# A change to a kernel

A Trainium2 kernel in raw Bass for eight cores. Each change is traced through the code before it is run; then its result is given, and at the end why.

## The inputs

From the reference program:

~~~python
kernel_name = 'mk_seq_postln_d1_jaxref_1024_683f3a'
def setup_inputs(seed: int = 0):
    np.random.seed(seed)
    _w = jnp.asarray
    def _L0_attn_setup():
        import jax, jax.numpy as jnp
        import numpy as np
        DIM = 1024
        NUM_HEADS = 16
        NUM_KV_HEADS = 2
        HEAD_DIM = DIM // NUM_HEADS
        REPEATS = NUM_HEADS // NUM_KV_HEADS
        WINDOW = 256
        HALF = WINDOW // 2
        BATCH, SEQ = (2, 2048)
        key = jax.random.key(seed)
        ks = jax.random.split(key, 9)
        sc = 1.0 / np.sqrt(DIM)
        return {'x': jax.random.normal(ks[0], (BATCH, SEQ, DIM), jnp.float32), 'Wq': jax.random.normal(ks[1], (DIM, NUM_HEADS * HEAD_DIM), jnp.float32) * sc, 'bq': jax.random.normal(ks[2], (NUM_HEADS * HEAD_DIM,), jnp.float32) * 0.01, 'Wk': jax.random.normal(ks[3], (DIM, NUM_KV_HEADS * HEAD_DIM), jnp.float32) * sc, 'bk': jax.random.normal(ks[4], (NUM_KV_HEADS * HEAD_DIM,), jnp.float32) * 0.01, 'Wv': jax.random.normal(ks[5], (DIM, NUM_KV_HEADS * HEAD_DIM), jnp.float32) * sc, 'bv': jax.random.normal(ks[6], (NUM_KV_HEADS * HEAD_DIM,), jnp.float32) * 0.01, 'Wo': jax.random.normal(ks[7], (DIM, DIM), jnp.float32) * sc, 'bo': jax.random.normal(ks[8], (DIM,), jnp.float32) * 0.01}
    _L0_attn_in = _L0_attn_setup()
    def _L0_ffn_setup():
        import jax, jax.numpy as jnp
        import numpy as np
        DIM = 1024
        def _reference_tuple_inner(x, W_r, W_k, W_v, mu_r, mu_k):
            B, T, C = x.shape
            x_prev = jnp.concatenate([jnp.zeros((B, 1, C), x.dtype), x[:, :-1, :]], axis=1)
            xr = mu_r * x + (1.0 - mu_r) * x_prev
            xk = mu_k * x + (1.0 - mu_k) * x_prev
            r = jax.nn.sigmoid(jnp.einsum('btc,dc->btd', xr, W_r))
            k = jnp.einsum('btc,dc->btd', xk, W_k)
            k_act = jnp.square(jax.nn.relu(k))
            out = r * jnp.einsum('btc,dc->btd', k_act, W_v)
            new_state = x[:, -1, :]
            return (out, new_state)
        key = jax.random.key(seed)
        ks = jax.random.split(key, 6)
        B, T, C = (8, 2048, DIM)
        x = jax.random.normal(ks[0], (B, T, C), dtype=jnp.float32)
        s = 1.0 / np.sqrt(C)
        W_r = jax.random.uniform(ks[1], (C, C), jnp.float32, -s, s)
        W_k = jax.random.uniform(ks[2], (C, C), jnp.float32, -s, s)
        W_v = jax.random.uniform(ks[3], (C, C), jnp.float32, -s, s)
        mu_r = jax.random.uniform(ks[4], (C,), jnp.float32)
        mu_k = jax.random.uniform(ks[5], (C,), jnp.float32)
        return {'x': x, 'W_r': W_r, 'W_k': W_k, 'W_v': W_v, 'mu_r': mu_r, 'mu_k': mu_k}
    _L0_ffn_in = _L0_ffn_setup()
    _d = {
        "L0_attn_x": _L0_attn_in["x"],
        "L0_attn_Wq": _L0_attn_in["Wq"],
        "L0_attn_bq": _L0_attn_in["bq"],
        "L0_attn_Wk": _L0_attn_in["Wk"],
        "L0_attn_bk": _L0_attn_in["bk"],
        "L0_attn_Wv": _L0_attn_in["Wv"],
        "L0_attn_bv": _L0_attn_in["bv"],
        "L0_attn_Wo": _L0_attn_in["Wo"],
        "L0_attn_bo": _L0_attn_in["bo"],
        "L0_ffn_W_r": _L0_ffn_in["W_r"],
        "L0_ffn_W_k": _L0_ffn_in["W_k"],
        "L0_ffn_W_v": _L0_ffn_in["W_v"],
        "L0_ffn_mu_r": _L0_ffn_in["mu_r"],
        "L0_ffn_mu_k": _L0_ffn_in["mu_k"],
    }
    _x0 = _d["L0_attn_x"]
    _d["L0_attn_x"] = jax.random.normal(jax.random.fold_in(jax.random.key(seed), 1), (4, 4096, 1024), dtype=_x0.dtype)
    del _x0
    return _d
~~~

## The kernel

This version passes the check below.

~~~python
import numpy as np
import concourse.bass as bass
import concourse.mybir as mybir
from concourse.bass_utils import run_bass_kernel_spmd
from contextlib import ExitStack
F32 = mybir.dt.float32
BF16 = mybir.dt.bfloat16
AF = mybir.ActivationFunctionType
ALU = mybir.AluOpType
D = 1024
KC = 8
B_ = 4
S = 4096
T = 2048
NT = 17
NB = 33
NKEY = 19
XC = 192 + T + 128
NP = 4 * NB
NH = 8
F0 = 54
FP = 14
NSLOT = F0 + FP * NH + 6
BIG = 1.0e30
XW = (512, 512, 512, 512, 320)
QLO = (128, 0, 0, 0, 0)
QHI = (512, 512, 512, 512, 192)
GSLOT = (None, 4, 20, 32, 44)
BT = 18
def plan_units():
    units, slot_units = [], {n: [] for n in range(-1, NSLOT)}
    def put(n, u):
        slot_units[n].append(len(units))
        units.append(u)
    put(-1, ("K", 0, 0))
    for dc in range(3):
        put(-1, ("q", 0, dc))
    todo = {0: [("q", 0, 3), ("q", 0, 4)], 1: [("q", 0, 5), ("q", 0, 6)], 2: [("q", 0, 7), ("V", 0, 0)]}
    todo.update({3: [("W", 0, 0)], 4: [("W", 0, 1)]})
    for g in range(1, 5):
        free = [n for n in range(GSLOT[g], NSLOT) if n not in (15, 16, 18, 19)]
        us = [("K", g, 0), ("V", g, 0), ("W", g, 0), ("W", g, 1)] + [("q", g, dc) for dc in range(8)]
        for n, u in zip(free, us):
            todo.setdefault(n, []).append(u)
    ffn = [("k", j) for j in range(4)] + [(a, t, nh) for a in "rv" for t in range(2) for nh in range(2)]
    for n in range(NSLOT):
        for u in todo.get(n, ()):
            put(n, u)
        tau, i = divmod(n - 10, 8)
        if 1 <= tau < NT and i in (0, 1):
            put(n, ("o", tau, i))
        if n in (15, 16):
            put(n, ("o", 0, n - 15))
        b, i = divmod(n - 2, 4)
        if 0 <= b < BT and n > 2:
            if n == 3:
                put(n, ("T", 0, 0))
            put(n, ("Tt"[i % 2], b, i // 2))
        h, f = divmod(n - F0, FP)
        if 0 <= h < NH and f < 12:
            u = ffn[f]
            put(n, ("k", h, u[1]) if u[0] == "k" else (u[0], 2 * h + u[1], u[2]))
    return units, slot_units
UNITS, SLOT = plan_units()
INDEX = {u: k for k, u in enumerate(UNITS)}
def plan_rows():
    used, sq1, y, sq2, fin = set(), [], [], [], []
    def place(n):
        while n in used and n < NP:
            n += 1
        used.add(n)
        return n
    tau = r = 0
    while tau < NT or r < 2 * NH:
        first = 17 if tau == 0 else 8 * tau + 12
        second = F0 + FP * (r // 2) + 11 + 2 * (r % 2)
        if r == 2 * NH or (tau < NT and first <= second):
            sq1.append(place(first))
            y.append(place(sq1[-1] + 2))
            tau += 1
        else:
            sq2.append(place(second))
            fin.append(place(sq2[-1] + 2))
            r += 1
    return sq1, y, sq2, fin
SQ1, YOUT, SQ2, FIN = plan_rows()
def plan_y():
    slots = {}
    for tau in range(NT):
        h = max(tau - 1, 0) // 2
        free = F0 + FP * (h - 1) - 9 if h >= 1 else 0
        slots.setdefault(max(YOUT[tau] + 1, free), []).append(tau)
    return slots
YT = plan_y()
BY_ACT = "KVqkrT"
ACT_COUNT, DVE_COUNT = [], []
for _u in UNITS:
    ACT_COUNT.append((ACT_COUNT[-1] if ACT_COUNT else 0) + (_u[0] in BY_ACT))
    DVE_COUNT.append((DVE_COUNT[-1] if DVE_COUNT else 0) + (_u[0] not in BY_ACT))
def build_nc():
    nc = bass.Bass("TRN2", target_bir_lowering=False)
    st = ExitStack()
    def dram(name, shape, kind="ExternalInput"):
        return nc.dram_tensor(name, shape, F32, kind=kind)
    def sb(name, shape, dt=BF16):
        return st.enter_context(nc.sbuf_tensor(name, shape, dt))
    def sem(name):
        return st.enter_context(nc.semaphore(name))
    xt_in = [dram("xt%d" % g, [4, 128, 2, XW[g]]) for g in range(5)]
    xres = dram("xres", [NT * 128, D])
    wq_in = dram("wq", [4, 128, KC, 256])
    wk_in = dram("wk", [128, KC, 128])
    wv_in = dram("wv", [128, KC, 128])
    wo_in = dram("wo", [KC, 128, D])
    wr_in = dram("wr", [KC, 128, D])
    wkf_in = dram("wkf", [KC, 128, D])
    wvf_in = dram("wvf", [KC, 128, D])
    cols_in = dram("cols", [128, 32])
    bo_in = dram("bo", [128, D])
    mask_in = dram("mask", [128, 2, 64])
    ident_in = dram("ident", [128, 256])
    out = dram("out", [T, D], "ExternalOutput")
    bufx = sb("bufx", [128, 2, KC, 512])
    bufq = sb("bufq", [128, KC, D])
    w16k = sb("w16k", [128, KC, 128])
    w16v = sb("w16v", [128, KC, 128])
    w16o = sb("w16o", [128, KC, D])
    w16r = sb("w16r", [128, KC, D])
    w16kf = sb("w16kf", [128, KC, D])
    w16vf = sb("w16vf", [128, KC, D])
    qy = sb("qy", [128, NT, 8, 128])
    k16 = sb("k16", [128, XC])
    vt = sb("vt", [128, 64 + XC + 64])
    v16 = sb("v16", [128, 2, NKEY, 128])
    p16 = sb("p16", [128, 2, 2, 2, 2, 320])
    pt = sb("pt", [128, 2, 2, 2, 5, 128])
    ao = sb("ao", [128, 2, 8, 128])
    zx = sb("zx", [128, 2, D], F32)
    yT = sb("yT", [128, 2, KC, 272])
    zb = sb("zb", [128, 2, D], F32)
    junk = sb("junk", [128, D])
    mask = sb("mask_s", [128, 2, 64])
    ident = sb("ident_s", [128, 256])
    cols = sb("cols_s", [128, 32], F32)
    bkm = sb("bkm", [128, 4], F32)
    nmax = sb("nmax", [128, 4, 2], F32)
    sall = sb("sall", [128, 2, 8], F32)
    rall = sb("rall", [128, 2, 8], F32)
    st1 = sb("st1", [128, 2, 12], F32)
    st2 = sb("st2", [128, 2, 12], F32)
    mhalf = sb("mhalf", [128, 1], F32)
    psc = st.enter_context(nc.psum_tensor("psc", [128, 4, 512], F32))
    po = st.enter_context(nc.psum_tensor("po", [128, 512], F32))
    pm = st.enter_context(nc.psum_tensor("pm", [128, 3, 512], F32))
    pm16 = pm[:, :, :].bitcast(BF16)
    xt = bufx
    krelu = vt[:, 0:1024].rearrange("p (a b) -> p a b", b=512)
    wq = [bufq[:, 2 * j:2 * j + 2, :].rearrange("p a (b c) -> p (a b) c", c=256) for j in range(4)]
    rows64, eye = ident[:, 0:128], ident[:, 128:256]
    qb = qy[:, :, :, :].rearrange("p t a b -> p (t a b)").rearrange("p (s a b) -> p s a b", a=8, b=64)
    xr = [bufx[:, 1 - h, 0:4, :].rearrange("p a (b c) -> p (a b) c", c=256) for h in range(2)]
    xk = [bufx[:, 1 - h, 4:8, :].rearrange("p a (b c) -> p (a b) c", c=256) for h in range(2)]
    kact = [bufq[:, 2 * h:2 * h + 2, :].rearrange("p a (b c) -> p (a b) c", c=256) for h in range(2)]
    th = [bufq[:, 4 + 2 * h:6 + 2 * h, :].bitcast(F32).rearrange("p a b -> p (a b)") for h in range(2)]
    bq_s, bk_s, bv_s = cols[:, 0:8], cols[:, 8:9], cols[:, 9:10]
    m_lo, m_hi = cols[:, 10:11], cols[:, 11:12]
    mur_s, muk_s = cols[:, 12:20], cols[:, 20:28]
    d_cols, d_mask, d_ident = sem("d_cols"), sem("d_mask"), sem("d_ident")
    d_bo = [sem("d_bo%d" % j) for j in range(2)]
    d_wk, d_wv, d_wo = sem("d_wk"), sem("d_wv"), sem("d_wo")
    d_wr, d_wkf, d_wvf = sem("d_wr"), sem("d_wkf"), sem("d_wvf")
    d_wq = [sem("d_wq%d" % j) for j in range(4)]
    d_xt = [sem("d_xt%d" % g) for g in range(5)]
    d_xres = [sem("d_xres%d" % j) for j in range(2)]
    d_out = [sem("d_out%d" % j) for j in range(2)]
    d_pt = [[sem("d_pt%d%d" % (r, j)) for j in range(2)] for r in range(2)]
    d_yT = [sem("d_yT%d" % j) for j in range(2)]
    s_qk, s_mm, s_av, s_lo = sem("s_qk"), sem("s_mm"), sem("s_av"), sem("s_lo")
    s_cst, s_mx, s_rc, s_nm = sem("s_cst"), sem("s_mx"), sem("s_rc"), sem("s_nm")
    s_ed, s_z2, s_pc, s_d, s_xk = sem("s_ed"), sem("s_z2"), sem("s_pc"), sem("s_d"), sem("s_xk")
    s_ka, s_xr = sem("s_ka"), sem("s_xr")
    s_ex, s_ea, s_ao, s_sq1 = sem("s_ex"), sem("s_ea"), sem("s_ao"), sem("s_sq1")
    s_y, s_sq2, s_o = sem("s_y"), sem("s_sq2"), sem("s_o")
    s_p, s_ln1, s_ln2 = sem("s_p"), sem("s_ln1"), sem("s_ln2")
    def key_group(b):
        return min((64 * b + 319) // 512, 4)
    def value_group(b):
        return min((b // 2 + 2 + b % 2) // 4, 4)
    def tensor(e):
        def qk(n):
            b, j = divmod(n, 4)
            if j == 0:
                e.wait_ge(s_ea, ACT_COUNT[INDEX[("K", key_group(b), 0)]])
            if b % 8 == 6 or b == 0:
                e.wait_ge(s_ea, ACT_COUNT[INDEX[("q", (b + 2) // 8, 2 * j + 1)]])
            if n >= 2:
                e.wait_ge(s_ex, n - 1)
            for g in range(2):
                e.matmul(psc[:, 2 * (n % 2) + g, 0:320],
                         qb[64 * g:64 * g + 64, b + 1, 2 * j:2 * j + 2, :],
                         k16[64 * g:64 * g + 64, 64 * b:64 * b + 320],
                         start=True, stop=False)
            for g in range(2):
                edges = psc[:, 2 * (n % 2) + g, 0:320].rearrange("p (c w) -> p c w", w=64)[:, 0:5:4, :]
                mm = e.matmul(edges, rows64[64 * g:64 * g + 64, :], mask[64 * g:64 * g + 64, :, :],
                              start=False, stop=True)
            mm.then_inc(s_qk, 1)
        def unit(u):
            kind, a, b = UNITS[u]
            bank = u % 3
            if u >= 3:
                if UNITS[u - 3][0] in BY_ACT:
                    e.wait_ge(s_ea, ACT_COUNT[u - 3])
                else:
                    e.wait_ge(s_ed, DVE_COUNT[u - 3])
            if kind in "Tt":
                g = "Tt".index(kind)
                if kind == "T":
                    e.wait_ge(s_nm, 2 * a + b + 1)
                src = p16[:, a % 2, b, g, :, :].rearrange("p s w -> p (s w)")
                for c in range(5):
                    mm = e.transpose(pm16[:, bank, 128 * c:128 * c + 128], src[:, 128 * c:128 * c + 128], eye)
            elif kind == "W":
                e.wait_ge(s_ea, ACT_COUNT[INDEX[("V", a, 0)]])
                if a == 0:
                    e.wait_ge(s_cst, 1)
                for c in range(-(-XW[a] // 128)):
                    lo = 512 * a + 64 - 64 * b + 128 * c
                    mm = e.transpose(pm16[:, bank, 128 * c:128 * c + 128], vt[:, lo:lo + 128], eye)
            elif kind in "KV":
                w, w_sem = (w16k, d_wk) if kind == "K" else (w16v, d_wv)
                if kind == "K":
                    e.wait_ge(d_xt[a], 64)
                if a == 0:
                    e.wait_ge(w_sem, 16)
                for kc in range(KC):
                    mm = e.matmul(pm[:, bank, 0:XW[a]], w[:, kc, :], xt[:, a % 2, kc, 0:XW[a]],
                                  start=(kc == 0), stop=(kc == KC - 1))
            elif kind == "q":
                if a == 0 and b % 2 == 0:
                    e.wait_ge(d_wq[b // 2], 16)
                for kc in range(KC):
                    mm = e.matmul(pm[:, bank, 0:QHI[a] - QLO[a]],
                                  wq[b // 2][:, kc, 128 * (b % 2):128 * (b % 2) + 128],
                                  xt[:, a % 2, kc, QLO[a]:QHI[a]],
                                  start=(kc == 0), stop=(kc == KC - 1))
            elif kind == "o":
                if b == 0:
                    e.wait_ge(s_ao, 2 * a + 1)
                if a == 0 and b == 0:
                    e.wait_ge(s_cst, 1)
                if a == 0 and b == 0:
                    e.wait_ge(d_wo, 128)
                for kc in range(KC):
                    mm = e.matmul(pm[:, bank, :], ao[:, a % 2, kc, :], w16o[:, kc, 512 * b:512 * b + 512],
                                  start=(kc == 0), stop=(kc == KC - 1))
            elif kind == "k":
                if b == 0:
                    e.wait_ge(s_xk, 8 * a + 8)
                if a == 0 and b == 0:
                    e.wait_ge(d_wkf, 128)
                for j in range(2):
                    dc = 2 * b + j
                    for kc in range(KC):
                        mm = e.matmul(pm[:, bank, 256 * j:256 * j + 256],
                                      w16kf[:, kc, 128 * dc:128 * dc + 128],
                                      xk[a % 2][:, kc, :],
                                      start=(kc == 0), stop=(kc == KC - 1))
            elif kind == "r":
                if a % 2 == 0 and b == 0:
                    e.wait_ge(s_xr, 8 * (a // 2) + 8)
                if a == 0 and b == 0:
                    e.wait_ge(d_wr, 128)
                for kc in range(KC):
                    mm = e.matmul(pm[:, bank, :],
                                  xr[(a // 2) % 2][:, kc, 128 * (a % 2):128 * (a % 2) + 128],
                                  w16r[:, kc, 512 * b:512 * b + 512],
                                  start=(kc == 0), stop=(kc == KC - 1))
            else:
                if a % 2 == 0 and b == 0:
                    e.wait_ge(s_ka, 4 * (a // 2) + 4)
                if a == 0 and b == 0:
                    e.wait_ge(d_wvf, 128)
                for kc in range(KC):
                    mm = e.matmul(pm[:, bank, :],
                                  kact[(a // 2) % 2][:, kc, 128 * (a % 2):128 * (a % 2) + 128],
                                  w16vf[:, kc, 512 * b:512 * b + 512],
                                  start=(kc == 0), stop=(kc == KC - 1))
            mm.then_inc(s_mm, 1)
        def av(b):
            r, k = b % 2, b // 2
            if b < BT:
                e.wait_ge(s_ea, ACT_COUNT[INDEX[("T", b, 1)]])
                e.wait_ge(s_ed, DVE_COUNT[INDEX[("t", b, 1)]])
            else:
                e.wait_ge(d_pt[r][0], 16 * ((b - BT) // 2 + 1))
                e.wait_ge(d_pt[r][1], 16 * ((b - BT) // 2 + 1))
            e.wait_ge(s_ed, DVE_COUNT[INDEX[("W", value_group(b), 1)]])
            if b >= 1:
                e.wait_ge(s_ao, b)
            even = [(0, 64, 2, k + r + 2), (0, 128, 0, k + r), (0, 128, 1, k + r + 1)]
            odd = [(0, 128, 3, k + 1), (0, 128, 4, k + 2), (64, 128, 2, k)]
            for kind, parts in enumerate((even, odd)):
                for m, (lo, hi, c, vc) in enumerate(parts):
                    if lo == 64:
                        e.wait_ge(s_lo, b + 1)
                    for g in range(2):
                        mm = e.matmul(po[64 * g:64 * g + 64, :].rearrange("p (s k q) -> p k s q", k=2, q=128)[:, kind, :, :],
                                      v16[lo:hi, (b + kind) % 2, vc, 64 * g:64 * g + 64],
                                      pt[lo:hi, r, :, g, c, :],
                                      start=(m == 0), stop=(m == 2),
                                      tile_position=(lo, 64 * g), skip_group_check=True)
                    if hi == 64:
                        mm.then_inc(s_lo, 1)
            mm.then_inc(s_av, 1)
        for u in SLOT[-1]:
            unit(u)
        e.wait_ge(d_mask, 16)
        e.wait_ge(d_ident, 16)
        qk(0)
        for n in range(NSLOT):
            if n < 3:
                for u in SLOT[n]:
                    unit(u)
            if n + 1 < NP:
                qk(n + 1)
            if n >= 3:
                for u in SLOT[n]:
                    unit(u)
            b, i = divmod(n - 7, 4)
            if 0 <= b < NB and i == 0:
                av(b)
    def scalar(e):
        e.add_instruction(mybir.InstLoadActFuncSet(
            name=nc.get_next_instruction_name(), act_func_set_id=0, ins=[], outs=[]))
        def exp_step(n):
            b, j = divmod(n, 4)
            e.wait_ge(s_mx, n + 1)
            if 2 <= b < BT + 2 and j % 2 == 0:
                e.wait_ge(s_mm, INDEX[("t", b - 2, j // 2)] + 1)
            if b >= BT + 2 and j % 2 == 0:
                e.wait_ge(d_pt[b % 2][j // 2], 16 * ((b - BT) // 2))
            for g in range(2):
                a = e.activation(p16[:, b % 2, j // 2, g, j % 2, :], psc[:, 2 * (n % 2) + g, 0:320], AF.Exp,
                                 bias=nmax[:, n % 4, g:g + 1],
                                 accum_out=sall[:, b % 2, 2 * j + g:2 * j + g + 1])
            a.then_inc(s_ex, 1)
        def evac(u):
            kind, a, b = UNITS[u]
            if kind not in BY_ACT:
                return
            src = pm[:, u % 3, :]
            e.wait_ge(s_mm, u + 1)
            if kind == "T":
                if a >= 2:
                    e.wait_ge(s_av, a - 1)
                e.activation(pt[:, a % 2, b, 0, :, :], pm16[:, u % 3, 0:640].rearrange("p (c q) -> p c q", q=128),
                             AF.Copy).then_inc(s_ea, 1)
            elif kind in "KV":
                if a == 0 and kind == "K":
                    e.wait_ge(s_cst, 1)
                if kind == "K":
                    dst = k16[:, 512 * a:512 * a + XW[a]]
                else:
                    dst = vt[:, 64 + 512 * a:64 + 512 * a + XW[a]]
                bias = bk_s if kind == "K" else bv_s
                edge = bkm[:, 0:2] if kind == "K" else bkm[:, 2:4]
                if a == 0:
                    e.activation(dst[:, 0:192], src[:, 0:192], AF.Identity, bias=edge[:, 0:1])
                    e.activation(dst[:, 192:512], src[:, 192:512], AF.Identity,
                                 bias=bias).then_inc(s_ea, 1)
                elif a == 4:
                    e.activation(dst[:, 0:192], src[:, 0:192], AF.Identity, bias=bias)
                    e.activation(dst[:, 192:320], src[:, 192:320], AF.Identity,
                                 bias=edge[:, 1:2]).then_inc(s_ea, 1)
                else:
                    e.activation(dst, src, AF.Identity, bias=bias).then_inc(s_ea, 1)
            elif kind == "q":
                w = QHI[a] - QLO[a]
                b0 = (512 * a + QLO[a] - 128) // 64
                e.activation(qb[:, b0 + 1:b0 + 1 + w // 64, b, :],
                             src[:, 0:w].rearrange("p (t c) -> p t c", c=64),
                             AF.Identity, bias=bq_s[:, b:b + 1]).then_inc(s_ea, 1)
            elif kind == "k":
                if a == 0 and b == 0:
                    e.wait_ge(s_mm, INDEX[("W", 1, 1)] + 1)
                if 4 * a + b >= 2:
                    e.wait_ge(s_ka, 4 * a + b - 1)
                e.activation(krelu[:, b % 2, :], src, AF.Relu).then_inc(s_ea, 1)
            else:
                if a >= 2 and b == 0:
                    e.wait_ge(s_ed, DVE_COUNT[INDEX[("v", a - 2, 1)]])
                e.activation(th[a % 2][:, 512 * b:512 * b + 512], src, AF.Tanh,
                             scale=0.5).then_inc(s_ea, 1)
        def ao_out(b):
            tau, half = divmod(b + 1, 2)
            e.wait_ge(s_av, b + 1)
            if tau >= 2 and half == 0:
                e.wait_ge(s_mm, INDEX[("o", tau - 2, 1)] + 1)
            e.activation(ao[:, tau % 2, :, 64 * half:64 * half + 64],
                         po[:, :].rearrange("p (a q) -> p a q", q=64), AF.Copy).then_inc(s_ao, 1)
        def square(u):
            kind, a, b = UNITS[u]
            if kind != "k":
                return
            e.wait_ge(s_ea, ACT_COUNT[u])
            if a >= 2 and b == 0:
                e.wait_ge(s_mm, INDEX[("v", 2 * (a - 2) + 1, 1)] + 1)
            e.activation(kact[a % 2][:, 2 * b:2 * b + 2, :],
                         krelu[:, b % 2, :].rearrange("p (a b) -> p a b", b=256),
                         AF.Square).then_inc(s_ka, 1)
        def squares_1(tau):
            before = sum(1 for m in SQ2 if m < SQ1[tau])
            e.wait_ge(s_ed, DVE_COUNT[INDEX[("o", tau, 1)]])
            if tau >= 1:
                e.wait_ge(s_sq1, tau)
            if before >= 1:
                e.wait_ge(s_sq2, before)
            if tau >= 2:
                e.wait_ge(s_ln1, tau - 1)
            e.activation(junk[:, :], zx[:, tau % 2, :], AF.Square,
                         accum_out=st1[:, tau % 2, 2:3]).then_inc(s_sq1, 1)
        def rows_y(tau):
            e.wait_ge(s_ln1, tau + 1)
            e.activation(qy[:, tau, :, :].rearrange("p a b -> p (a b)"), zx[:, tau % 2, :],
                         AF.Identity, scale=st1[:, tau % 2, 8:9],
                         bias=st1[:, tau % 2, 9:10]).then_inc(s_y, 1)
        def squares_2(r):
            before = sum(1 for m in SQ1 if m <= SQ2[r])
            e.wait_ge(s_z2, r + 1)
            e.wait_ge(s_sq1, before)
            if r >= 1:
                e.wait_ge(s_sq2, r)
            if r >= 2:
                e.wait_ge(s_ln2, r - 1)
            e.activation(junk[:, :], zb[:, r % 2, :], AF.Square,
                         accum_out=st2[:, r % 2, 2:3]).then_inc(s_sq2, 1)
        def rows_out(r):
            e.wait_ge(s_ln2, r + 1)
            e.activation(zb[:, r % 2, :], zb[:, r % 2, :], AF.Identity,
                         scale=st2[:, r % 2, 8:9], bias=st2[:, r % 2, 9:10]).then_inc(s_o, 1)
        for u in SLOT[-1]:
            evac(u)
        exp_step(0)
        for n in range(NSLOT):
            if n < 3:
                for u in SLOT[n]:
                    evac(u)
            if n + 1 < NP:
                exp_step(n + 1)
            for u in SLOT[n - 1]:
                square(u)
            b, i = divmod(n - 8, 4)
            if 0 <= b < NB and i == 0:
                ao_out(b)
            if n in SQ1:
                squares_1(SQ1.index(n))
            if n in YOUT:
                rows_y(YOUT.index(n))
            if n in SQ2:
                squares_2(SQ2.index(n))
            if n in FIN:
                rows_out(FIN.index(n))
            if n >= 3:
                for u in SLOT[n]:
                    evac(u)
    def vector(e):
        e.memset(vt[:, 0:64], 0.0)
        e.memset(vt[:, 64 + XC:128 + XC], 0.0)
        e.memset(ao[:, 0, :, 0:64], 0.0)
        e.memset(mhalf[:, :], -0.5)
        e.wait_ge(d_cols, 16)
        e.tensor_tensor(bkm[:, 0:1], bk_s, m_lo, ALU.mult)
        e.tensor_tensor(bkm[:, 1:2], bk_s, m_hi, ALU.mult)
        e.tensor_tensor(bkm[:, 2:3], bv_s, m_lo, ALU.mult)
        e.tensor_tensor(bkm[:, 3:4], bv_s, m_hi, ALU.mult).then_inc(s_cst, 1)
        def max_step(n):
            e.wait_ge(s_qk, n + 1)
            e.tensor_reduce(nmax[:, n % 4, :], psc[:, 2 * (n % 2):2 * (n % 2) + 2, 0:320],
                            mybir.AxisListType.X, ALU.max, negate=True).then_inc(s_mx, 1)
        def normalise(b, pair):
            e.wait_ge(s_ex, 4 * b + 2 * pair + 2)
            e.reciprocal(rall[:, b % 2, 4 * pair:4 * pair + 4],
                         sall[:, b % 2, 4 * pair:4 * pair + 4]).then_inc(s_rc, 1)
            e.wait_ge(s_rc, 2 * b + pair + 1)
            for j in range(2):
                for g in range(2):
                    part = p16[:, b % 2, pair, g, j, :]
                    r = 4 * pair + 2 * j + g
                    t = e.tensor_scalar(part, part, rall[:, b % 2, r:r + 1], None, ALU.mult)
            t.then_inc(s_nm, 1)
        def evac(u):
            kind, a, b = UNITS[u]
            if kind in BY_ACT:
                return
            src = pm[:, u % 3, :]
            e.wait_ge(s_mm, u + 1)
            if kind == "t":
                if a >= 2:
                    e.wait_ge(s_av, a - 1)
                e.tensor_copy(pt[:, a % 2, b, 1, :, :],
                              pm16[:, u % 3, 0:640].rearrange("p (c q) -> p c q", q=128)).then_inc(s_ed, 1)
            elif kind == "W":
                chunks = -(-XW[a] // 128)
                e.tensor_copy(v16[:, b, 4 * a:4 * a + chunks, :],
                              pm16[:, u % 3, 0:128 * chunks].rearrange("p (c q) -> p c q", q=128)).then_inc(s_ed, 1)
            elif kind == "o":
                z = zx[:, a % 2, 512 * b:512 * b + 512]
                if b == 0:
                    e.wait_ge(d_xres[a % 2], 16 * (a // 2 + 1))
                    if a >= 2:
                        e.wait_ge(s_ln1, a - 1)
                e.scalar_tensor_tensor(z, src, 1.0, z, ALU.mult, ALU.add,
                                       accum_out=st1[:, a % 2, b:b + 1]).then_inc(s_ed, 1)
            else:
                e.wait_ge(s_ea, ACT_COUNT[INDEX[("r", a, b)]])
                if a >= 2 and b == 0:
                    e.wait_ge(d_out[a % 2], 16 * (a // 2))
                e.scalar_tensor_tensor(zb[:, a % 2, 512 * b:512 * b + 512],
                                       th[a % 2][:, 512 * b:512 * b + 512], 1.0, src,
                                       ALU.add, ALU.mult).then_inc(s_ed, 1)
        def second_sum(r):
            e.wait_ge(s_ed, DVE_COUNT[INDEX[("v", r, 1)]])
            if r >= 2:
                e.wait_ge(s_ln2, r - 1)
            e.scalar_tensor_tensor(zb[:, r % 2, :], zb[:, r % 2, :], 0.5,
                                   qy[:, r + 1, :, :].rearrange("p a b -> p (a b)"),
                                   ALU.mult, ALU.add,
                                   accum_out=st2[:, r % 2, 0:1]).then_inc(s_z2, 1)
        def shift_diff(h):
            par = h % 2
            e.wait_ge(d_yT[par], 16 * (2 * (h // 2) + 2 + par))
            if h == 0:
                e.wait_ge(d_yT[1], 16)
            if h < 2:
                e.wait_ge(s_mm, INDEX[("q", 3 + h, 7)] + 1)
            e.tensor_copy(yT[:, par, :, 15:16], yT[:, 1 - par, :, 271:272]).then_inc(s_pc, 1)
            if h >= 2:
                e.wait_ge(s_mm, INDEX[("r", 2 * (h - 2) + 1, 1)] + 1)
            e.wait_ge(s_pc, h + 1)
            e.tensor_tensor(xr[par][:, :, :], yT[:, par, :, 16:272], yT[:, par, :, 15:271],
                            ALU.subtract).then_inc(s_d, 1)
        def mix_k(h, c):
            par = h % 2
            if c == 0:
                e.wait_ge(s_d, h + 1)
            e.scalar_tensor_tensor(xk[par][:, c, :], xr[par][:, c, :], muk_s[:, c:c + 1],
                                   yT[:, par, c, 15:271], ALU.mult, ALU.add).then_inc(s_xk, 1)
        def mix_r(h, c):
            par = h % 2
            e.scalar_tensor_tensor(xr[par][:, c, :], xr[par][:, c, :], mur_s[:, c:c + 1],
                                   yT[:, par, c, 15:271], ALU.mult, ALU.add).then_inc(s_xr, 1)
        max_step(0)
        for n in range(NSLOT):
            if n + 1 < NP:
                max_step(n + 1)
            b, i = divmod(n - 1, 4)
            if 0 <= b < NB and i in (0, 2):
                normalise(b, i // 2)
            for u in SLOT[n - 1]:
                if UNITS[u][0] == "v" and UNITS[u][2] == 1:
                    second_sum(UNITS[u][1])
            h, c = divmod(n - F0 + 10, FP)
            if 0 <= h < NH and c < 8:
                if c == 0:
                    shift_diff(h)
                mix_k(h, c)
            h, i = divmod(n - F0 + 2, FP)
            if 0 <= h < NH and i < 6:
                for c in ((0, 1), (2, 3), (4,), (5,), (6,), (7,))[i]:
                    mix_r(h, c)
            for u in SLOT[n]:
                evac(u)
    def gpsimd(e):
        def x_piece(g, j):
            e.dma_start(xt[:, g % 2, 2 * j:2 * j + 2, 0:XW[g]], xt_in[g].ap()[j]).then_inc(d_xt[g], 16)
        def wq_piece(j):
            e.dma_start(wq[j], wq_in.ap()[j]).then_inc(d_wq[j], 16)
        def add_xres(tau):
            e.wait_ge(d_bo[tau % 2], 16 * (tau // 2 + 1))
            e.dma_start(zx[:, tau % 2, :], xres.ap()[128 * tau:128 * tau + 128, :],
                        accum_op=ALU.add).then_inc(d_xres[tau % 2], 16)
        def wo_piece(c):
            e.dma_start(w16o[:, c, :], wo_in.ap()[c]).then_inc(d_wo, 16)
        e.dma_start(w16k[:, :, :], wk_in.ap()).then_inc(d_wk, 16)
        for j in range(4):
            x_piece(0, j)
        e.wait_ge(d_wk, 16)
        wq_piece(0)
        e.dma_start(mask[:, :, :], mask_in.ap()).then_inc(d_mask, 16)
        e.dma_start(ident[:, :], ident_in.ap()).then_inc(d_ident, 16)
        wq_piece(1)
        e.wait_ge(d_xt[0], 64)
        wq_piece(2)
        e.wait_ge(d_wq[0], 16)
        wq_piece(3)
        e.wait_ge(d_wq[1], 16)
        e.dma_start(w16v[:, :, :], wv_in.ap()).then_inc(d_wv, 16)
        for j in range(4):
            x_piece(1, j)
        e.wait_ge(d_wq[2], 16)
        for c in range(2):
            wo_piece(c)
        e.wait_ge(d_wq[3], 16)
        for c in range(2, 5):
            wo_piece(c)
        e.wait_ge(d_xt[1], 64)
        for c in range(5, 8):
            wo_piece(c)
        for j in range(2):
            add_xres(j)
        def small(ins, s=s_p):
            nonlocal n_p
            n_p += 1
            ins.then_inc(s, 1)
            e.wait_ge(s_p, n_p)
        n_p = 0
        def layer_norm(stat, two, masked, done):
            total = stat[:, 0:1]
            if two:
                small(e.tensor_tensor(stat[:, 3:4], stat[:, 0:1], stat[:, 1:2], ALU.add))
                total = stat[:, 3:4]
            small(e.tensor_scalar(stat[:, 4:5], total, -1.0 / D, 0.0, ALU.mult, ALU.add))
            small(e.tensor_tensor(stat[:, 5:6], stat[:, 4:5], stat[:, 4:5], ALU.mult))
            small(e.tensor_scalar(stat[:, 6:7], stat[:, 2:3], 1.0 / D, 1e-5, ALU.mult, ALU.add))
            small(e.tensor_tensor(stat[:, 7:8], stat[:, 6:7], stat[:, 5:6], ALU.subtract))
            if masked:
                small(e.tensor_tensor(stat[:, 10:11], stat[:, 7:8], mhalf[:, :], ALU.pow))
                small(e.tensor_tensor(stat[:, 8:9], stat[:, 10:11], m_lo, ALU.mult))
            else:
                small(e.tensor_tensor(stat[:, 8:9], stat[:, 7:8], mhalf[:, :], ALU.pow))
            e.tensor_tensor(stat[:, 9:10], stat[:, 4:5], stat[:, 8:9], ALU.mult).then_inc(done, 1)
        e.wait_ge(s_cst, 1)
        for n in range(NSLOT):
            if n - 1 in SQ1:
                tau = SQ1.index(n - 1)
                e.wait_ge(s_sq1, tau + 1)
                layer_norm(st1[:, tau % 2, :], True, tau == 0, s_ln1)
            if n - 6 in YOUT[:NT - 2]:
                add_xres(YOUT.index(n - 6) + 2)
            piece = 3 * (n // 4 - 2) + n % 4 if n >= 8 and n % 4 < 3 else -1
            if 0 <= piece < 36:
                e.wait_ge(s_ex, n)
            if 0 <= piece < 4:
                if piece == 0:
                    e.wait_ge(s_mm, INDEX[("q", 0, 7)] + 1)
                x_piece(2, piece)
            if 4 <= piece < 9:
                e.dma_start(w16kf[:, piece - 4, :], wkf_in.ap()[piece - 4]).then_inc(d_wkf, 16)
            if 9 <= piece < 13:
                if piece == 9:
                    e.wait_ge(s_mm, INDEX[("q", 1, 7)] + 1)
                x_piece(3, piece - 9)
            if 13 <= piece < 16:
                e.dma_start(w16kf[:, piece - 8, :], wkf_in.ap()[piece - 8]).then_inc(d_wkf, 16)
            if 16 <= piece < 19:
                e.dma_start(w16r[:, piece - 16, :], wr_in.ap()[piece - 16]).then_inc(d_wr, 16)
            if 19 <= piece < 23:
                if piece == 19:
                    e.wait_ge(s_mm, INDEX[("q", 2, 7)] + 1)
                x_piece(4, piece - 19)
            if 23 <= piece < 28:
                e.dma_start(w16r[:, piece - 20, :], wr_in.ap()[piece - 20]).then_inc(d_wr, 16)
            if 28 <= piece < 36:
                e.dma_start(w16vf[:, piece - 28, :], wvf_in.ap()[piece - 28]).then_inc(d_wvf, 16)
            if n - 1 in SQ2:
                r = SQ2.index(n - 1)
                e.wait_ge(s_sq2, r + 1)
                layer_norm(st2[:, r % 2, :], False, False, s_ln2)
    def sync(e):
        e.dma_start(cols[:, :], cols_in.ap()).then_inc(d_cols, 16)
        e.wait_ge(d_xt[1], 64)
        for j in range(2):
            e.dma_start(zx[:, j, :], bo_in.ap()).then_inc(d_bo[j], 16)
        def p_transpose(b, pair):
            r = b % 2
            e.wait_ge(s_nm, 2 * b + pair + 1)
            e.wait_ge(s_av, b - 1)
            if b >= BT + 2:
                e.wait_ge(d_pt[r][pair], 16 * ((b - BT) // 2))
            e.dma_start(pt[:, r, pair, :, :, :].rearrange("p g c q -> p (g c) q"),
                        p16[:, r, pair, :, :, :].rearrange("p g s w -> p (g s w)"),
                        transpose=True).then_inc(d_pt[r][pair], 16)
        def y_transpose(tau, par, col, before):
            e.wait_ge(s_y, tau + 1)
            if before >= 1:
                e.wait_ge(d_yT[par], 16 * before)
            e.dma_start(yT[:, par, :, 16 + col:144 + col], qy[:, tau, :, :],
                        transpose=True).then_inc(d_yT[par], 16)
        for n in range(NSLOT):
            b, j = divmod(n - 1, 4)
            if BT <= b < NB and j in (0, 2):
                p_transpose(b, j // 2)
            for tau in YT.get(n, ()):
                if tau == 0:
                    y_transpose(0, 1, 128, 0)
                    continue
                h, half = divmod(tau - 1, 2)
                par = h % 2
                if half == 0 and h >= 1:
                    e.wait_ge(s_pc, h)
                y_transpose(tau, par, 128 * half, 2 * (h // 2) + par + half)
            if n - 1 in YOUT[:NT - 2]:
                tau = YOUT.index(n - 1)
                e.wait_ge(s_y, tau + 1)
                e.dma_start(zx[:, tau % 2, :], bo_in.ap()).then_inc(d_bo[tau % 2], 16)
            if n - 1 in FIN:
                r = FIN.index(n - 1)
                e.wait_ge(s_o, r + 1)
                if r >= 2:
                    e.wait_ge(d_out[r % 2], 16 * (r // 2))
                e.dma_start(out.ap()[128 * r:128 * r + 128, :], zb[:, r % 2, :]) \
                    .then_inc(d_out[r % 2], 16)
        e.wait_ge(d_out[0], 16 * NH)
        e.wait_ge(d_out[1], 16 * NH)
    with nc.Block() as block:
        @block.sync
        def _(e):
            sync(e)
        @block.gpsimd
        def _(e):
            gpsimd(e)
        @block.tensor
        def _(e):
            tensor(e)
        @block.scalar
        def _(e):
            scalar(e)
        @block.vector
        def _(e):
            vector(e)
    st.close()
    nc.finalize()
    return nc
_NC_CACHE = None
def _get_nc():
    global _NC_CACHE
    if _NC_CACHE is None:
        _NC_CACHE = build_nc()
    return _NC_CACHE
def _by_chunks(w):
    return np.ascontiguousarray(w.reshape(KC, 128, w.shape[1]))
def _rows_first(w):
    n = w.shape[1]
    return np.ascontiguousarray(w.reshape(KC, 128, n).transpose(1, 0, 2))
def _host_inputs(L0_attn_x, L0_attn_Wq, L0_attn_bq, L0_attn_Wk, L0_attn_bk,
                 L0_attn_Wv, L0_attn_bv, L0_attn_Wo, L0_attn_bo,
                 L0_ffn_W_r, L0_ffn_W_k, L0_ffn_W_v, L0_ffn_mu_r, L0_ffn_mu_k):
    x = np.ascontiguousarray(np.asarray(L0_attn_x, dtype=np.float32))
    heads = np.array([h for i in range(8) for h in (i, 8 + i)])
    order = (heads[:, None] * 64 + np.arange(64)[None, :]).reshape(-1)
    wq = _rows_first(np.asarray(L0_attn_Wq, np.float32)[:, order])
    r = np.arange(128)[:, None] % 64
    w = np.arange(64)[None, :]
    mask = np.stack([np.where(w >= r, 0.0, -BIG), np.where(w < r, 0.0, -BIG)], 1).astype(np.float32)
    shared = dict(
        wq=np.ascontiguousarray(wq.reshape(128, KC, 4, 256).transpose(2, 0, 1, 3)),
        wk=_rows_first(np.asarray(L0_attn_Wk, np.float32)),
        wv=_rows_first(np.asarray(L0_attn_Wv, np.float32)),
        wo=_by_chunks(np.asarray(L0_attn_Wo, np.float32)[order, :]),
        wr=_by_chunks(np.asarray(L0_ffn_W_r, np.float32).T),
        wkf=_by_chunks(np.asarray(L0_ffn_W_k, np.float32).T),
        wvf=_by_chunks(np.asarray(L0_ffn_W_v, np.float32).T),
        bo=np.ascontiguousarray(np.tile(np.asarray(L0_attn_bo, np.float32).reshape(1, D), (128, 1))),
        mask=mask,
        ident=np.concatenate([np.tile(np.eye(64, dtype=np.float32), (2, 2)),
                              np.eye(128, dtype=np.float32)], 1),
    )
    bq = np.asarray(L0_attn_bq, np.float32)[order].reshape(8, 128).T
    in_maps = []
    for core in range(8):
        b, h = divmod(core, 2)
        t0 = h * T
        lo = t0 - 192
        xp = np.zeros((XC, D), dtype=np.float32)
        s_lo, s_hi = max(lo, 0), min(lo + XC, S)
        xp[s_lo - lo:s_hi - lo, :] = x[b, s_lo:s_hi, :]
        xT = np.ascontiguousarray(xp.T).reshape(KC, 128, XC).transpose(1, 0, 2)
        cols = np.zeros((128, 32), dtype=np.float32)
        cols[:, 0:8] = bq
        cols[:, 8] = np.asarray(L0_attn_bk, np.float32)
        cols[:, 9] = np.asarray(L0_attn_bv, np.float32)
        cols[:, 10] = 0.0 if h == 0 else 1.0
        cols[:, 11] = 1.0 if h == 0 else 0.0
        cols[:, 12:20] = np.asarray(L0_ffn_mu_r, np.float32).reshape(8, 128).T
        cols[:, 20:28] = np.asarray(L0_ffn_mu_k, np.float32).reshape(8, 128).T
        m = dict(shared)
        for g in range(5):
            xg = xT[:, :, 512 * g:512 * g + XW[g]].reshape(128, 4, 2, XW[g])
            m["xt%d" % g] = np.ascontiguousarray(xg.transpose(1, 0, 2, 3))
        m["xres"] = np.ascontiguousarray(xp[64:64 + NT * 128, :])
        m["cols"] = cols
        in_maps.append(m)
    return in_maps
def kernel(**inputs):
    in_maps = _host_inputs(**inputs)
    nc = _get_nc()
    res = run_bass_kernel_spmd(nc, in_maps, core_ids=list(range(8)))
    full = np.empty((B_, S, D), dtype=np.float32)
    for core in range(8):
        b, h = divmod(core, 2)
        full[b, h * T:(h + 1) * T, :] = np.asarray(res.results[core]["out"])
    return full
~~~

## The check

Each version is built for the chip and then run in the instruction-level simulator with its race detector on. The run must end, and the outputs must be finite and agree with the reference within bounds. A version can fail by a data race, a semaphore race, a deadlock, NaN or inf, wrong values, a read of memory that it has not written, or a refusal by the build. The simulator fills memory that was never written with NaN and refuses most reads of bytes that still belong to an earlier tile.

## Change 1, to the kernel above

~~~diff
--- before.py
+++ after.py
@@ -546,10 +546,6 @@
                 e.wait_ge(s_d, h + 1)
             e.scalar_tensor_tensor(xk[par][:, c, :], xr[par][:, c, :], muk_s[:, c:c + 1],
                                    yT[:, par, c, 15:271], ALU.mult, ALU.add).then_inc(s_xk, 1)
-        def mix_r(h, c):
-            par = h % 2
-            e.scalar_tensor_tensor(xr[par][:, c, :], xr[par][:, c, :], mur_s[:, c:c + 1],
-                                   yT[:, par, c, 15:271], ALU.mult, ALU.add).then_inc(s_xr, 1)
         max_step(0)
         for n in range(NSLOT):
             if n + 1 < NP:
@@ -565,10 +561,6 @@
                 if c == 0:
                     shift_diff(h)
                 mix_k(h, c)
-            h, i = divmod(n - F0 + 2, FP)
-            if 0 <= h < NH and i < 6:
-                for c in ((0, 1), (2, 3), (4,), (5,), (6,), (7,))[i]:
-                    mix_r(h, c)
             for u in SLOT[n]:
                 evac(u)
     def gpsimd(e):
@@ -630,6 +622,11 @@
             else:
                 small(e.tensor_tensor(stat[:, 8:9], stat[:, 7:8], mhalf[:, :], ALU.pow))
             e.tensor_tensor(stat[:, 9:10], stat[:, 4:5], stat[:, 8:9], ALU.mult).then_inc(done, 1)
+        def mix_r(h, c):
+            par = h % 2
+            e.wait_ge(s_xk, 8 * h + c + 1)
+            small(e.tensor_scalar(xr[par][:, c, :], xr[par][:, c, :], mur_s[:, c:c + 1], None, ALU.mult))
+            e.tensor_tensor(xr[par][:, c, :], xr[par][:, c, :], yT[:, par, c, 15:271], ALU.add).then_inc(s_xr, 1)
         e.wait_ge(s_cst, 1)
         for n in range(NSLOT):
             if n - 1 in SQ1:
@@ -663,6 +660,9 @@
                 e.dma_start(w16r[:, piece - 20, :], wr_in.ap()[piece - 20]).then_inc(d_wr, 16)
             if 28 <= piece < 36:
                 e.dma_start(w16vf[:, piece - 28, :], wvf_in.ap()[piece - 28]).then_inc(d_wvf, 16)
+            h, c = divmod(n - F0 + 6, FP)
+            if 0 <= h < NH and c < 8:
+                mix_r(h, c)
             if n - 1 in SQ2:
                 r = SQ2.index(n - 1)
                 e.wait_ge(s_sq2, r + 1)
@@ -699,6 +699,8 @@
                 par = h % 2
                 if half == 0 and h >= 1:
                     e.wait_ge(s_pc, h)
+                if half == 0 and h >= 2:
+                    e.wait_ge(s_xr, 8 * h - 8)
                 y_transpose(tau, par, 128 * half, 2 * (h // 2) + par + half)
             if n - 1 in YOUT[:NT - 2]:
                 tau = YOUT.index(n - 1)
~~~

### Trace

1. The hunks in order.
 - Hunk 1 removes Vector's `mix_r`, an in-place fused multiply-add on `xr[par][:, c, :]`, incrementing `s_xr`.
 - Hunk 2 removes its calls, six Vector slots per h.
 - Hunk 3 adds `mix_r` in `gpsimd`: wait `s_xk`, `tensor_scalar` multiply through `small` (`s_p`), then `tensor_tensor` add of `yT` incrementing `s_xr`.
 - Hunk 4 calls it at `divmod(n - F0 + 6, FP)`, c < 8.
 - Hunk 5 adds in `sync`, for half 0 and h >= 2, `e.wait_ge(s_xr, 8 * h - 8)` before `y_transpose`.

2. Operands and names. `xr[par][:, c, :]` is [128,256] bf16; `yT[:, par, c, 15:271]` is [128,256] bf16, starting on an element boundary; `mur_s[:, c:c+1]` is [128,1] fp32. All are SBUF, so the rule that GpSimd cannot touch PSUM does not bite. `tensor_scalar` with `None` as second scalar is the call form of `normalise`, and a [128,1] column already reaches this engine as `m_lo`, though as a tensor input. The Trainium skill does not say whether a pointer scalar is legal for GpSimd; no printed line or cited rule forbids it, so a small doubt remains. `mur_s` bytes are in `cols`; `e.wait_ge(s_cst, 1)` precedes the loop, and Vector set `s_cst` after `wait_ge(d_cols, 16)`. `small` and `n_p` exist before the first call.

3. Does the GpSimd write overtake `mix_k`'s read of `xr`? `mix_k(h, c)` increments `s_xk` once; the wait is `8 * h + c + 1`. For h=0,c=0 it is 1; h=3,c=5 gives 30; h=7,c=7 gives 64, equal to the total. Vector alone increments `s_xk`, in queue order, so value 8h+c+1 means that `mix_k(h,c)` has finished. It closes here.

4. Are `xr` and `yT` written for GpSimd? `shift_diff(h)` waits `d_yT[par]`, copies column 15, waits `s_pc >= h+1`, then subtracts with `s_d`. `mix_k(h,0)` waits `s_d >= h+1`. The `s_xk` increments follow those waits on Vector, so GpSimd inherits both the transpose DMAs and column 15.

5. The two GpSimd instructions are dependent: the multiply writes `xr`, the add reads it. `small` increments `s_p` on the multiply and waits `n_p`. The Trainium skill warns that consecutive Pool instructions are no barrier; here a wait stands between, and both use the same partitions. The next call touches another c. `s_p` has one producer engine, and every small op waits at once, so counts cannot be met by another increment.

6. Tensor's `r` unit waits `s_xr >= 8 * (a // 2) + 8`. There are still eight increments per h, on the add alone: 8 for h=0, 32 for h=3, 64 for h=7. The slots run from 48+14h to 55+14h; the last is 153, below NSLOT=54+112+6=172, so all calls occur.

7. Reuse of `xr`. `shift_diff(h)` for h >= 2 waits `s_mm` through `("r", 2*(h-2)+1, 1)`, which itself followed `s_xr >= 8(h-2)+8`. All GpSimd accesses of that parity are complete. For h=0 and 1 the previous occupant is `xt`; the `("q", 3 + h, 7)` wait remains on Vector before `s_d`.

8. Reuse of `yT`. Formerly `s_pc >= h` covered Vector's `mix_r(h-2)`, because `shift_diff(h-1)` came later in that queue. That no longer covers GpSimd reads. Is the new wait the right number? `mix_r(h-2,7)` brings `s_xr` to 8(h-2)+8 = 8h-8: h=2 gives 8, h=5 gives 32, h=7 gives 48. Exact. The half-1 transpose follows on the same sequencer, so the wait covers it too. `mix_k(h-2)` remains covered by `s_pc`.

9. Column 15 is outside the transposes: it is written by `shift_diff(h)`'s `tensor_copy` while `mix_r(h-2)` read it on another engine. Is this write ordered? `shift_diff(h)` first waits `d_yT[par] >= 16 * (2*(h//2)+2+par)`, which needs this h's two transposes, issued only after `s_xr >= 8h-8`. For h=2, `d_yT[0] >= 64` needs tau 5 and 6, both after `s_xr >= 8`. For h=7 the count is 16*9=144, including tau 16. It closes through the DMA semaphore.

10. Deadlock through GpSimd's queue. `mix_r(h,c)` at slot 48+14h+c needs Vector slot 44+14h+c. `shift_diff(h)` at Vector slot 44+14h needs `s_y` for tau 2h+2, hence `s_ln1` on GpSimd near slot 16h+29. For h=0 that is about 29 against Vector 44. Near the end, `SQ1[16]` is 140, so ln1 is at GpSimd slot 141; `shift_diff(7)` is at 142 and `mix_r(7,0)` only at 146. Before slot 141 GpSimd has to pass `mix_r(6,7)` at 139, which needs Vector 135. For h=6, sq2 takes 124, `SQ1[14]` moves to 125, ln1 is at 126; `mix_r(5,7)` at 125 needs Vector 121, below 128. No cycle.

11. Deadlock through `sync`. For group h its transposes sit no earlier than 54+14(h-1)-9 = 31+14h; the wait needs GpSimd slot 27+14h, which needs Vector slot 23+14h. Those Vector slots use `p_transpose` and output DMAs from sync slots already earlier. `add_xres` at `YOUT`+6 waits a bias DMA from sync slot `YOUT`+1; the `s_xr` that sync may need by then lies at least four slots before that sync slot. For `v`, the `d_out` wait at 62+14h needs sync 54+14h, which comes before h+2's transposes; even those need only GpSimd 55+14h and Vector 51+14h, still earlier. No cycle.

12. Other GpSimd work delayed: `piece` waits `s_ex >= n` end at n=54, scalar slot 52, which does not depend on `mix_r(0)`. `layer_norm` for st2 in h runs near 66+14h, after `mix_r(h)` at 55+14h, and `second_sum` needs older ones. The `r` unit at slot 58+14h needs GpSimd 55+14h: ordered.

13. Values: (yT[t]-yT[t-1])*mur + yT[t-1] is unchanged algebra. The new form rounds the product to bf16 before the add, one extra relative error of about 2^-9 into a matmul feeding a tanh. That is small against the bf16 already used for xr, and it stays finite.

14. Forecast: the riskiest new access is GpSimd's read of `yT` against the next transposes and against the column-15 copy. The line `e.wait_ge(s_xr, 8 * h - 8)` closes the first directly and the second through `d_yT`. No fault ranks; the leftover doubt is the pointer scalar on this engine. A pass is expected.

Verdict before the run: it passes the check (chance of passing: 89 in 100).

### Result

The version passed the check.

## Why change 1 passed

A near version was refused by the build:

~~~text
ValueError: I-490: Engine Pool is invalid for TensorScalarPtr instruction. Must be DVE. A scalar_tensor_tensor runs only on the Vector engine (DVE), and the compiler refuses the program. Use nc.vector.scalar_tensor_tensor
  line 722, in build_nc: @block.gpsimd
  line 724, in _: gpsimd(e)
  line 665, in gpsimd: mix_r(h, c)
  line 628, in mix_r: e.scalar_tensor_tensor(xr[par][:, c, :], xr[par][:, c, :], mur_s[:, c:c + 1],
~~~

From that version to this one:

~~~diff
--- before.py
+++ after.py
@@ -626,6 +626,6 @@
             par = h % 2
             e.wait_ge(s_xk, 8 * h + c + 1)
-            e.scalar_tensor_tensor(xr[par][:, c, :], xr[par][:, c, :], mur_s[:, c:c + 1],
-                                   yT[:, par, c, 15:271], ALU.mult, ALU.add).then_inc(s_xr, 1)
+            small(e.tensor_scalar(xr[par][:, c, :], xr[par][:, c, :], mur_s[:, c:c + 1], None, ALU.mult))
+            e.tensor_tensor(xr[par][:, c, :], xr[par][:, c, :], yT[:, par, c, 15:271], ALU.add).then_inc(s_xr, 1)
         e.wait_ge(s_cst, 1)
         for n in range(NSLOT):
~~~

The deciding rule comes from the build message: `scalar_tensor_tensor` runs only on the Vector engine. The near version moved `mix_r` to `gpsimd` and kept `e.scalar_tensor_tensor(xr[par][:, c, :], ...)`, so the build stopped with I-490. This version splits it into `small(e.tensor_scalar(..., mur_s[:, c:c + 1], None, ALU.mult))` and `e.tensor_tensor(..., ALU.add).then_inc(s_xr, 1)`, and the build accepts both on Pool, the [128,1] scalar included.

The split adds a read of the product just written; `small` waits `s_p` between the two.

The move also takes `mix_r`'s `yT` reads off Vector's queue. Before the change, `s_pc` at `h` covered them, since `shift_diff(h-1)` followed `mix_r(h-2)` there. Now `e.wait_ge(s_xr, 8 * h - 8)` in `sync` does: `mix_r(h-2, 7)` brings `s_xr` to exactly 8h-8 before the next transpose into that half. The column 15 copy then waits for those transposes through `d_yT`. `e.wait_ge(s_xk, 8 * h + c + 1)` keeps the in-place multiply behind `mix_k`. What happens without these waits was not run.

On a chip. No chip run of this version is shown, and a pass in the simulator leaves that open.

The trace in hindsight. The forecast was right. Steps 3, 5, 8 and 9 carry the ordering, and step 2 the legality that the near version's message concerns.

Step 10's slots hold. In `plan_rows`, `place` moves a slot only while `n < NP`, which is 132, so r=11 takes `SQ2` 137 and `FIN` 139, `SQ1[16]` stays at 140, ln1 runs at GpSimd slot 141 and `YOUT[16]` is 142. `mix_r(6,7)` at 139 comes before 141 and `mix_r(7,0)` at 146 after it.

The pass settles step 2's open door for the build and simulator: a Pool `tensor_scalar` accepts `mur_s[:, c:c + 1]` as its scalar.

To carry over. When a fused in-place op moves from Vector to GpSimd, check that the builder allows that instruction on Pool, put a wait between the split halves, and replace each ordering that Vector's queue gave, such as the reuse of the buffer it reads.
